# A change to a kernel

A Trainium2 kernel in raw Bass. Each change is traced through the code before it is run; then its result is given, and at the end why.

## The inputs

From the reference program:

~~~python
kernel_name = 'mk_macaron_d1_jaxref_r8_72aaf0'
_drawn_inputs = setup_inputs
def setup_inputs(seed: int=0):
    np.random.seed(seed)
    _w = jnp.asarray
    def _L0_attn_setup():
        import jax, jax.numpy as jnp
        import numpy as np
        N_HEADS = 16
        ROPE_BASE = 10000.0
        def _rope(x):
            B, L, H, Dh = x.shape
            half = Dh // 2
            inv_freq = 1.0 / ROPE_BASE ** (jnp.arange(0, half, dtype=jnp.float32) / half)
            ang = jnp.arange(L, dtype=jnp.float32)[:, None] * inv_freq[None, :]
            cos = jnp.concatenate([jnp.cos(ang), jnp.cos(ang)], axis=-1).astype(x.dtype)
            sin = jnp.concatenate([jnp.sin(ang), jnp.sin(ang)], axis=-1).astype(x.dtype)
            cos = cos[None, :, None, :]
            sin = sin[None, :, None, :]
            x1, x2 = (x[..., :half], x[..., half:])
            rot = jnp.concatenate([-x2, x1], axis=-1)
            return x * cos + rot * sin
        key = jax.random.key(seed)
        k1, k2, k3 = jax.random.split(key, 3)
        B, L, D = (2, 256, 128)
        x = jax.random.normal(k1, (B, L, D), dtype=jnp.float32)
        w_qkv = jax.random.normal(k2, (3 * D, D), dtype=jnp.float32) * D ** (-0.5)
        w_out = jax.random.normal(k3, (D, D), dtype=jnp.float32) * D ** (-0.5)
        return {'x': x, 'w_qkv': w_qkv, 'w_out': w_out}
    _L0_attn_in = _L0_attn_setup()
    def _L0_ffn_setup():
        import jax, jax.numpy as jnp
        import numpy as np
        B, S, D, E, F = (2, 256, 128, 14, 256)
        key = jax.random.key(seed)
        k = jax.random.split(key, 4)
        h = jax.random.normal(k[0], (B, S, D), dtype=jnp.float32)
        router_w = jax.random.normal(k[1], (D, E), dtype=jnp.float32) * 0.02
        w1 = jax.random.uniform(k[2], (E, D, F), dtype=jnp.float32, minval=-1.0, maxval=1.0) * float(np.sqrt(6.0 / D))
        w2 = jax.random.uniform(k[3], (E, F, D), dtype=jnp.float32, minval=-1.0, maxval=1.0) * float(np.sqrt(6.0 / F))
        b1 = jnp.zeros((E, F), dtype=jnp.float32)
        b2 = jnp.zeros((E, D), dtype=jnp.float32)
        return {'h': h, 'router_w': router_w, 'w1': w1, 'b1': b1, 'w2': w2, 'b2': b2}
    _L0_ffn_in = _L0_ffn_setup()
    _d = {'L0_attn_x': _L0_attn_in['x'], 'L0_attn_w_qkv': _L0_attn_in['w_qkv'], 'L0_attn_w_out': _L0_attn_in['w_out'], 'L0_ffn_router_w': _L0_ffn_in['router_w'], 'L0_ffn_w1': _L0_ffn_in['w1'], 'L0_ffn_b1': _L0_ffn_in['b1'], 'L0_ffn_w2': _L0_ffn_in['w2'], 'L0_ffn_b2': _L0_ffn_in['b2']}
    _x0 = _d['L0_attn_x']
    _d['L0_attn_x'] = jax.random.normal(jax.random.fold_in(jax.random.key(seed), 1), (4, 1024, 128), dtype=_x0.dtype)
    del _x0
    return _d
def setup_inputs(seed=0):
    import zlib
    import numpy as np
    out = dict(_drawn_inputs(seed))
    spreads = {'L0_ffn_b1': (0.0, 0.711), 'L0_ffn_b2': (0.0, 0.684)}
    factors = {}
    for name, (base, spread) in spreads.items():
        noise = np.random.default_rng([zlib.crc32(name.encode()), seed]).standard_normal(out[name].shape)
        drawn = base * np.exp(spread * noise) if base else spread * noise
        out[name] = jnp.asarray(drawn.astype(out[name].dtype))
    for name, factor in factors.items():
        out[name] = (out[name] * factor).astype(out[name].dtype)
    return out
~~~

## The kernel

This version passes the check below. Parts that the changes do not touch are left out, as marked.

~~~python
import concourse.bass as bass
from concourse import mybir
from contextlib import ExitStack
FP32 = mybir.dt.float32
BF16 = mybir.dt.bfloat16
ALU = mybir.AluOpType
ACT = mybir.ActivationFunctionType
AX = mybir.AxisListType
P = 128
B, L, D = 4, 1024, 128
H, DH = 16, 8
LT = L // P
HALF = 512
NC = L // HALF
# ... lines 15 to 17 left out
SCALE = float(DH) ** -0.5
STACK = 9 * DH
SHIFT = 96
KROWS = SHIFT + 3
SLOTS = 4
# ... lines 23 to 35 stand in the diff
        self.nc, self.ctx = nc, ctx
    def sb(self, name, shape, dt=FP32):
        return self.ctx.enter_context(self.nc.sbuf_tensor(name, shape, dt))
    def ps(self, name, shape, dt=FP32):
        return self.ctx.enter_context(self.nc.psum_tensor(name, shape, dt))
    def sem(self, name):
        return self.ctx.enter_context(self.nc.semaphore(name))
def over_batches(eng, batch):
    batch(0)
    with eng.Fori(1, B) as b:
        batch(b)
def wait_past(eng, sem, value):
    if not isinstance(value, int) or value > 0:
        eng.wait_ge(sem, value)
def setup_stage(nc, mem, x, w_qkv, w_out, cos, sin, consts):
    m = mem
    s_id = m.sem("identity_made")
    s_ld = m.sem("weights_loaded")
    s_x = m.sem("x_loaded")
    s_tr = m.sem("weights_transposed")
    s_ev = m.sem("weights_copied")
# ... lines 57 to 63 stand in the diff
        def _(sp):
            sp.dma_start(wraw[:, 0:3, :], w_qkv.rearrange("(t p) d -> p t d", p=P)).then_inc(s_ld, 16)
            sp.dma_start(wraw[:, 3, :], w_out).then_inc(s_ld, 16)
            sp.dma_start(m.cos[:, :], cos).then_inc(s_x, 16)
            sp.dma_start(m.sin[:, :], sin).then_inc(s_x, 16)
# ... lines 69 to 77 stand in the diff
            pool.wait_ge(s_id, 1)
            pool.affine_select(out=m.ident[:, :], in_=m.ident[:, :], compare_op=ALU.not_equal, fill=1.0,
                               base=0, pattern=[[-1, P]], channel_multiplier=1).then_inc(s_id, 1)
            pool.wait_ge(s_id, 2)
            pool.tensor_copy(m.ident_bf[:, :], m.ident[:, :]).then_inc(s_id, 1)
# ... lines 83 to 88 left out
            pool.memset(m.ones_bf[:, :], 1.0).then_inc(s_set, 1)
            pool.wait_ge(s_set, 6)
            pool.affine_select(out=m.upper[:, :], in_=m.ones_bf[:, :], compare_op=ALU.is_ge, fill=0.0,
                               base=0, pattern=[[1, P]], channel_multiplier=-1).then_inc(s_set, 1)
# ... lines 93 to 95 left out
        def _(dve):
            dve.memset(m.probs[:, 0, 0, 0:D], 0.0).then_inc(s_zero, 1)
            dve.memset(m.ones[:, :], 1.0)
            dve.memset(m.zeros[:, :], 0.0)
            for s in range(4):
                dve.memset(m.qs[64:96, s, :, :], 0.0)
                dve.memset(m.ks[64:96, s, :, :], 0.0)
                last = dve.memset(m.ks[SHIFT:KROWS, s, :, :], 1.0)
            last.then_inc(s_neg, 1)
            dve.wait_ge(s_ev, 1)
            for half, src, sign in ((0, 1, -1.0), (1, 0, 1.0)):
                for n in range(2):
                    o = m.wrT[:, n, :].rearrange("p (h s d) -> p h s d", s=2, d=DH // 2)[:, :, half, :]
                    i = m.wT[:, n, :].rearrange("p (h s d) -> p h s d", s=2, d=DH // 2)[:, :, src, :]
                    last = dve.tensor_scalar(o, i, sign, None, ALU.mult)
            last.then_inc(s_neg, 1)
            dve.wait_ge(s_neg, 2)
        @block.tensor
        def _(pe):
            pe.wait_ge(s_ld, 32)
            pe.wait_ge(s_id, 2)
            for t in range(4):
                last = pe.transpose(tp[0][:, t * P:(t + 1) * P], wraw[:, t, :], m.ident[:, :])
            last.then_inc(s_tr, 1)
        @block.scalar
        def _(act):
            act.wait_ge(s_tr, 1)
            act.activation(m.wT[:, :, :], tp[0][:, :].rearrange("p (t d) -> p t d", t=4), ACT.Copy).then_inc(s_ev, 1)
            act.wait_ge(s_ev, 1)
def layer_norm_stats(dve, m, stats_done, step):
    for t in range(TILES):
        dve.bn_stats(m.stats[:, t, :], m.x[:, t // LT, t % LT, :]).then_inc(stats_done, 1)
    dve.wait_ge(stats_done, TILES)
    mean0, dev0, mean1, dev1 = (m.stats[:, :, n] for n in (1, 2, 4, 5))
    s, d, v, q = (m.ln_tmp[:, n, :] for n in range(4))
    dve.tensor_tensor(s, mean0, mean1, ALU.add).then_inc(step, 1)
    dve.tensor_tensor(d, mean0, mean1, ALU.subtract).then_inc(step, 1)
    dve.tensor_tensor(v, dev0, dev1, ALU.add).then_inc(step, 1)
    dve.wait_ge(step, 2)
    dve.tensor_tensor(q, d, d, ALU.mult).then_inc(step, 1)
    dve.tensor_scalar(m.mean[:, :], s, 0.5, None, ALU.mult).then_inc(step, 1)
    dve.wait_ge(step, 4)
    dve.scalar_tensor_tensor(out=d, in0=q, scalar=D / 4.0, in1=v, op0=ALU.mult, op1=ALU.add).then_inc(step, 1)
    dve.wait_ge(step, 6)
    dve.tensor_scalar(m.veps[:, :], d, 1.0 / D, EPS, ALU.mult, ALU.add).then_inc(step, 1)
# ... lines 141 to 143 left out
def normalise(dve, m, b, xn, xn_done):
    for i in range(LT):
        t = b * LT + i
        dve.tensor_scalar(xn[:, i, :], m.x[:, b, i, :], m.mean[:, bass.ds(t, 1)], m.rstd[:, bass.ds(t, 1)],
                          ALU.subtract, ALU.mult).then_inc(xn_done, 1)
def ffn_stage(nc, mem, name, w1, b1, w2, b2, router):
    m = mem
    sem = lambda s: m.sem(f"{name}_{s}")
    stats_done, ln_step = sem("stats_done"), sem("ln_step")
# ... lines 153 to 177 stand in the diff
            sp.dma_start(m.router[:, :], router).then_inc(router_loaded, 16)
            sp.dma_start(m.b1_rows[:, :], b1.rearrange("e (c p) -> (e c) p", p=P)).then_inc(bias_loaded, 16)
            sp.dma_start(m.wx[:, :, W1:W1 + F], w1.rearrange("e p f -> p e f")).then_inc(w_loaded, 16)
            for c in range(FC):
# ... lines 182 to 385 stand in the diff
                    t = LT * b + i
                    dve.scalar_tensor_tensor(out=m.x[:, b, i, :], in0=m.rows[:, b, i, :], scalar=m.half_p[:, t:t + 1],
                                             in1=m.x[:, b, i, :], op0=ALU.mult, op1=ALU.add).then_inc(combined, 1)
            dve.wait_ge(combined, TILES)
def project_stage(nc, mem):
# ... lines 391 to 394 left out
    xn_done = m.sem("xn_done")
    xn_turned = m.sem("xn_turned")
# ... lines 397 to 410 left out
    with nc.Block() as block:
        @block.vector
        def _(dve):
            layer_norm_stats(dve, m, stats_done, ln_step)
            dve.wait_ge(rstd_done, 1)
            def batch(b):
                wait_past(dve, xn_turned, NC * b)
                normalise(dve, m, b, m.xn, xn_done)
                for c in range(NC):
                    dve.wait_ge(proj_done, b * NC + c + 1)
                    wait_past(dve, roped, (b * NC + c) * 2)
                    cs = slice(c * HALF, (c + 1) * HALF)
                    for n in range(2):
                        dve.tensor_tensor(m.tcos[:, n, :], banks[c][2 * n], m.cos[:, cs], ALU.mult).then_inc(scaled, 1)
                        dve.tensor_tensor(m.tsin[:, n, :], banks[c][2 * n + 1], m.sin[:, cs], ALU.mult).then_inc(scaled, 1)
                    for n in range(2):
                        dve.wait_ge(scaled, (b * NC + c) * 4 + 2 * n + 2)
                        wait_past(dve, lo_done, (b * NC + c) * 2)
                        dve.tensor_tensor(m.roped[:, n, :], m.tcos[:, n, :], m.tsin[:, n, :], ALU.add).then_inc(roped, 1)
                for c in range(NC):
                    dve.wait_ge(v_done, b * NC + c + 1)
                    dve.tensor_copy(m.v[:, b, 4 * c:4 * c + 4, :], banks[0][c].rearrange("p (t d) -> p t d", d=D)).then_inc(v_kept, 1)
            over_batches(dve, batch)
        @block.tensor
        def _(pe):
            def batch(b):
                for c in range(NC):
                    pe.wait_ge(xn_done, b * LT + 4 * c + 4)
                    wait_past(pe, scaled, b * 8)
                    for t in range(4):
                        last = pe.transpose(m.st[c][:, t * P:(t + 1) * P], m.xn[:, 4 * c + t, :], m.ident[:, :])
                    last.then_inc(xn_turned, 1)
                for c in range(NC):
# ... lines 444 to 446 left out
                    for n in range(2):
                        pe.matmul(banks[c][2 * n], m.wT[:, n, :], m.xnT[:, cs], start=True, stop=True)
                        last = pe.matmul(banks[c][2 * n + 1], m.wrT[:, n, :], m.xnT[:, cs], start=True, stop=True)
                    last.then_inc(proj_done, 1)
                pe.wait_ge(scaled, b * 8 + 4)
                for c in range(NC):
                    for t in range(4):
                        i = 4 * c + t
                        last = pe.matmul(banks[0][c][:, t * P:(t + 1) * P], m.xnT[:, i * P:(i + 1) * P], m.wT[:, 2, :],
# ... lines 456 to 459 left out
        def _(act):
            def batch(b):
                for c in range(NC):
                    act.wait_ge(xn_turned, b * NC + c + 1)
                    wait_past(act, v_done, b * NC)
                    act.activation(m.xnT[:, c * HALF:(c + 1) * HALF], m.st[c][:, :], ACT.Copy).then_inc(xnT_done, 1)
                wait_past(act, stored, b * STORES)
                for c in range(NC):
                    cs = slice(c * HALF, (c + 1) * HALF)
                    for n in range(2):
                        k = 2 * c + n + 1
                        act.wait_ge(roped, b * 4 + k)
                        act.activation(m.parts[:, n, 0, cs], m.roped[:, n, :], ACT.Copy).then_inc(hi_done, 1)
                    for n in range(2):
                        k = 2 * c + n + 1
                        act.wait_ge(rest1, b * 4 + k)
                        act.activation(m.parts[:, n, 1, cs], m.rest[:, n, :], ACT.Copy).then_inc(mid_done, 1)
            over_batches(act, batch)
        @block.gpsimd
        def _(pool):
            layer_norm_roots(pool, m, ln_step, rstd_done)
            def batch(b):
                for c in range(NC):
                    cs = slice(c * HALF, (c + 1) * HALF)
                    for n in range(2):
                        k = 2 * c + n + 1
                        pool.wait_ge(hi_done, b * 4 + k)
                        wait_past(pool, lo_done, b * 4 + 2 * c)
                        pool.tensor_tensor(m.rest[:, n, :], m.roped[:, n, :], m.parts[:, n, 0, cs], ALU.subtract).then_inc(rest1, 1)
                    for n in range(2):
                        k = 2 * c + n + 1
                        pool.wait_ge(mid_done, b * 4 + k)
                        pool.tensor_tensor(m.parts[:, n, 2, cs], m.rest[:, n, :], m.parts[:, n, 1, cs], ALU.subtract).then_inc(lo_done, 1)
# ... lines 493 to 495 left out
            def batch(b):
                sp.wait_ge(lo_done, b * 4 + 4)
                sp.wait_ge(mid_done, b * 4 + 4)
                sp.wait_ge(hi_done, b * 4 + 4)
                for part in range(3):
                    for copy in range(3):
                        sp.dma_start(m.q_store(b, part, copy), m.parts[:, 0, part, :]).then_inc(stored, 16)
                    sp.dma_start(m.k_store(b, part), m.parts[:, 1, part, :]).then_inc(stored, 16)
            over_batches(sp, batch)
            sp.wait_ge(stored, B * STORES)
def attention_stage(nc, mem):
# ... lines 507 to 548 left out
        kind, ahead, j = turn
# ... lines 550 to 569 left out
        kind, ahead, j = turn
# ... lines 571 to 678 left out
    with nc.Block() as block:
# ... lines 680 to 711 left out
        def _(pool):
# ... lines 713 to 716 left out
            def split_maxima(b, u):
                g = NG * b + u
                mx = m.maxima[:, u % 2, :]
# ... lines 720 to 753 left out
def output_stage(nc, mem):
    m = mem
    turned = m.sem("attn_turned")
    kept = m.sem("attnT_kept")
    out_done = m.sem("out_projected")
    added = m.sem("x_added")
    with nc.Block() as block:
        @block.tensor
        def _(pe):
            for b in range(B):
                for c in range(NC):
                    wait_past(pe, kept, NC * b)
                    for t in range(4):
                        last = pe.transpose(m.st[c][:, t * P:(t + 1) * P], m.attn[:, b, 4 * c + t, :], m.ident[:, :])
                    last.then_inc(turned, 1)
                for c in range(NC):
                    pe.wait_ge(kept, NC * b + c + 1)
                    wait_past(pe, added, NC * b)
                    for t in range(4):
                        last = pe.matmul(m.av[c][:, t * P:(t + 1) * P], m.xnT[:, (4 * c + t) * P:(4 * c + t + 1) * P],
                                         m.wT[:, 3, :], start=True, stop=True)
                    last.then_inc(out_done, 1)
        @block.scalar
        def _(act):
            for b in range(B):
                for c in range(NC):
                    act.wait_ge(turned, NC * b + c + 1)
                    wait_past(act, out_done, NC * b)
                    act.activation(m.xnT[:, c * HALF:(c + 1) * HALF], m.st[c][:, :], ACT.Copy).then_inc(kept, 1)
        @block.vector
        def _(dve):
            for b in range(B):
                for c in range(NC):
                    dve.wait_ge(out_done, NC * b + c + 1)
                    xs = m.x[:, b, 4 * c:4 * c + 4, :]
                    dve.tensor_tensor(xs, m.av[c][:, :].rearrange("p (t d) -> p t d", d=D), xs, ALU.add).then_inc(added, 1)
            dve.wait_ge(added, NC * B)
def program(nc, x, w_qkv, w_out, router, w1, b1, w2, b2, cos, sin, consts, out):
    with ExitStack() as ctx:
# ... lines 793 to 807 left out
        m.ident = m.sb("identity", [P, P])
        m.ident_bf = m.sb("identity_bf", [P, P], BF16)
        m.wT = m.sb("w_transposed", [P, 4, D])
        m.wrT = m.sb("w_rotated", [P, 2, D])
        m.cos = m.sb("rope_cos", [P, L])
        m.sin = m.sb("rope_sin", [P, L])
        m.stats = m.sb("ln_stats", [P, TILES, 6])
        m.ln_tmp = m.sb("ln_steps", [P, 4, TILES])
        m.mean = m.sb("ln_mean", [P, TILES])
# ... lines 817 to 823 stand in the diff
        m.vgroup = m.sb("v_group", [P, 2, LT, GH, 32])
        m.maxima = m.sb("maxima", [P, 2, GH * LT])
        m.mneg = m.sb("maxima_negated", [P, GH * LT])
        m.zeros = m.sb("zeros", [P, GH * LT])
# ... lines 828 to 834 stand in the diff
        m.av = [m.ps(f"av{i}", [P, HALF]) for i in range(2)]
        shared = m.sb("shared", [P, SHARED])
        at = [0]
        def take(n):
            at[0] += n
            assert at[0] <= SHARED
            return shared[:, at[0] - n:at[0]]
        m.probs = take(2 * GH * L).rearrange("p (s h t) -> p s h t", s=2, h=GH)
        m.v = take(B * LT * D).rearrange("p (b i d) -> p b i d", b=B, i=LT)
        m.parts = take(3 * L).bitcast(BF16).rearrange("p (n i t) -> p n i t", n=2, i=3)
        m.xn = m.probs[:, 0, 0, :].rearrange("p (i d) -> p i d", d=D)
        m.tcos = m.probs[:, 0, 1, :].rearrange("p (n t) -> p n t", n=2)
        m.tsin = m.probs[:, 0, 2, :].rearrange("p (n t) -> p n t", n=2)
        m.roped = m.probs[:, 0, 3, :].rearrange("p (n t) -> p n t", n=2)
# ... lines 849 to 859 stand in the diff
        m.b1_rows = m.sb("b1_rows", [E * FC, P])
        m.rt = [m.sb(f"routing{i}", [P, TILES, E]) for i in range(5)]
        m.choice = m.sb("choice", [P, TILES, E], BF16)
# ... lines 863 to 872 stand in the diff
        m.block_f = m.sb("block_count", [1, BLOCKS])
# ... lines 874 to 881 stand in the diff
        attention_stage(nc, m)
        output_stage(nc, m)
        ffn_stage(nc, m, "ffn2", w1, b1, w2, b2, router)
        s_out = m.sem("out_stored")
        with nc.Block() as block:
# ... lines 887 to 890 left out
def rope_tables():
    import numpy as np
    half = DH // 2
    inv = (np.float32(1.0) / np.power(np.float32(10000.0), np.arange(half, dtype=np.float32) / np.float32(half))).astype(np.float32)
    ang = (np.arange(L, dtype=np.float32)[:, None] * inv[None, :]).astype(np.float32)
    cos = np.concatenate([np.cos(ang), np.cos(ang)], axis=-1).astype(np.float32).T
    sin = np.concatenate([np.sin(ang), np.sin(ang)], axis=-1).astype(np.float32).T
# ... lines 898 to 904 stand in the diff
    import numpy as _np
    import concourse.bacc as _bacc
    from concourse import mybir as _mybir
    from concourse.bass_utils import run_bass_kernel_spmd as _run
    nc = _bacc.Bacc("TRN2", target_bir_lowering=False, num_devices=1)
    arrays, args = {}, []
    cos, sin = rope_tables()
    given = [(n, inputs[n]) for n in _INS] + [("rope_cos", cos), ("rope_sin", sin), ("shape_constants", shape_constants())]
    for name, a in given:
        a = _np.ascontiguousarray(a)
        arrays[f"in_{name}_dram"] = a
        args.append(nc.dram_tensor(f"in_{name}_dram", a.shape, _mybir.dt.from_np(a.dtype), kind="ExternalInput").ap())
# ... lines 917 to 920 left out
~~~

## The check

Each version is built for the chip and then run in the instruction-level simulator with its race detector on. The run must end, and the outputs must be finite and agree with the reference within bounds. A version can fail by a data race, a semaphore race, a deadlock, NaN or inf, wrong values, a read of memory that it has not written, or a refusal by the build. The simulator fills memory that was never written with NaN and refuses most reads of bytes that still belong to an earlier tile.

## Change 1, to the kernel above

~~~diff
--- before.py
+++ after.py
@@ -23,13 +23,17 @@
 E, F = 14, 256
 FC = F // P
 TILES = B * LT
-BLOCKS = TILES + E - 1
-RING = 3
+HT = TILES // 2
+RING = 5
+HR = -(-(HT + E - 1) // RING)
+ROUNDS = 2 * HR
+BLOCKS = ROUNDS * RING
+HB = BLOCKS // 2
 W1, B1 = 0, F
 W2 = B1 + FC
 B2 = W2 + FC * D
 WX = B2 + D
-assert BLOCKS % RING == 0
+assert HR % 2 == 0
 SHARED = 2 * GH * L + B * LT * D + 3 * L
 class Memory:
     def __init__(self, nc, ctx):
@@ -57,7 +61,7 @@
     s_neg = m.sem("weights_rotated")
     s_set = m.sem("constants_set")
     s_zero = m.sem("zeros_made")
-    wraw = m.sb("w_raw", [P, 4, D])
+    wraw = m.xnT[:, 0:4 * D].rearrange("p (t d) -> p t d", t=4)
     tp = m.st
     with nc.Block() as block:
         @block.sync
@@ -69,9 +73,10 @@
             sp.dma_start(m.x[:, :, :, :], x.rearrange("b (i p) d -> p b i d", p=P)).then_inc(s_x, 16)
             sp.dma_start(m.consts[:, :], consts).then_inc(s_x, 16)
             sp.wait_ge(s_zero, 1)
-            zeros = m.probs[:, 0:1, 0, 0:D].to_broadcast([P, BLOCKS, D])
-            sp.dma_start(m.slots_in.rearrange("n p d -> p n d"), zeros).then_inc(s_x, 16)
-            sp.wait_ge(s_x, 80)
+            zeros = m.probs[:, 0:1, 0, 0:D].to_broadcast([P, HB, D])
+            for h in range(2):
+                sp.dma_start(m.slots_in[h].rearrange("n p d -> p n d"), zeros).then_inc(s_x, 16)
+            sp.wait_ge(s_x, 96)
         @block.gpsimd
         def _(pool):
             pool.memset(m.ident[:, :], 0.0).then_inc(s_id, 1)
@@ -153,25 +158,35 @@
     rstd_done, xn_done = sem("rstd_done"), sem("xn_done")
     router_loaded, bias_loaded, w_loaded = sem("router_loaded"), sem("bias_loaded"), sem("experts_loaded")
     bias_turned, bias_kept = sem("bias_turned"), sem("bias_kept")
-    turned, kept, copied = sem("xn_turned"), sem("xnT_kept"), sem("xn_copied")
+    turned, kept = sem("xn_turned"), sem("xnT_kept")
     logits_done = sem("logits_done")
     r = sem("routing_step")
     exped, prefixed, placed = sem("router_exp"), sem("prefixed"), sem("slots_placed")
-    scattered = sem("rows_scattered")
+    scattered = [sem(f"half{h}_scattered") for h in range(2)]
     gathered = [sem(f"rows_gathered{b}") for b in range(B)]
-    block_loaded = [sem(f"block{i}_loaded") for i in range(RING)]
-    block_stored = [sem(f"block{i}_stored") for i in range(RING)]
+    round_loaded = [sem(f"round{i}_loaded") for i in range(2)]
+    round_stored = [sem(f"round{i}_stored") for i in range(2)]
     block_turned, block_kept = sem("block_turned"), sem("block_kept")
     w_copied = sem("block_weights_copied")
     hidden_done, gelu_done = sem("hidden_done"), sem("gelu_done")
     y_done, y_kept = sem("y_done"), sem("y_kept")
     combined = sem("combined")
-    xs, ys = m.slots_in, m.slots_out
+    CHUNKS = TILES // 4
+    CHOICE, SHIFTED, ROUTING = 5, 6, 23
+    UP, DOWN = 2, 4
     logits = m.av[0][:, 0:TILES * E].rearrange("p (t e) -> p t e", e=E)
-    prefix = m.mx[0][:, 0:TILES * E].rearrange("p (t e) -> p t e", e=E)
-    totals = m.mx[0][:, HALF:HALF + TILES * E].rearrange("p (t e) -> p e t", e=E)
-    own = [m.st[0][:, :], m.st[1][:, :], m.mx[0][:, 0:HALF]]
-    yb = [m.av[0][:, 0:D], m.av[1][:, 0:D], m.mx[1][:, 0:D]]
+    own = [m.st[0][:, :], m.st[1][:, :], m.mx[0][:, 0:HALF], m.mx[0][:, HALF:], m.mx[1][:, 0:HALF]]
+    yb = [m.av[0][:, 0:D], m.av[1][:, 0:D], m.mx[1][:, HALF:HALF + D]]
+    yb = [yb[i % 3] for i in range(RING)]
+    assert len(own) == RING
+    def blocks(eng, step):
+        for k in range(2 * RING):
+            step(k, k)
+        with eng.Fori(1, BLOCKS // (2 * RING)) as it:
+            for i in range(2 * RING):
+                step(it * 2 * RING + i, i)
+    def late(k, n):
+        return not isinstance(k, int) or k >= n
     with nc.Block() as block:
         @block.sync
         def _(sp):
@@ -182,204 +197,226 @@
                 sp.dma_start(m.wx[:, :, W2 + c * D:W2 + (c + 1) * D],
                              w2[:, c * P:(c + 1) * P, :].rearrange("e p d -> p e d")).then_inc(w_loaded, 16)
             sp.dma_start(m.wx[:, :, B2:B2 + D], b2.unsqueeze(0).to_broadcast([P, E, D])).then_inc(w_loaded, 16)
-            sp.wait_ge(scattered, 16 * TILES)
-            def load(j, i):
-                sp.dma_start(m.xblk[:, i, :], xs[j, :, :]).then_inc(block_loaded[i], 16)
-            def store(j, i):
-                sp.wait_ge(y_kept, j + 1)
-                sp.dma_start(ys[j, :, :], m.yblk[:, i, :]).then_inc(block_stored[i], 16)
-            for i in range(RING):
-                load(i, i)
-            with sp.Fori(0, BLOCKS // RING - 1) as it:
-                for i in range(RING):
-                    sp.wait_ge(block_turned, it * RING + i + 1)
-                    load(it * RING + RING + i, i)
-                    store(it * RING + i, i)
-            for i in range(RING):
-                store(BLOCKS - RING + i, i)
-            for i in range(RING):
-                sp.wait_ge(block_stored[i], 16 * (BLOCKS // RING))
+            def load(n):
+                h, at = n // HR, n % HR * RING
+                sp.dma_start(m.xblk[:, n % 2, :, :], m.slots_in[h][at:at + RING, :, :].rearrange("n p d -> p n d"))\
+                    .then_inc(round_loaded[n % 2], 16)
+            sp.wait_ge(scattered[0], 16 * HT)
+            load(0)
+            load(1)
+            for n in range(ROUNDS):
+                if n + 2 < ROUNDS:
+                    if n + 2 == HR:
+                        sp.wait_ge(scattered[1], 16 * HT)
+                    sp.wait_ge(block_turned, RING * (n + 1))
+                    load(n + 2)
+                sp.wait_ge(y_kept, RING * (n + 1))
+                h, at = n // HR, n % HR * RING
+                sp.dma_start(m.slots_out[h][at:at + RING, :, :].rearrange("n p d -> p n d"), m.yblk[:, n % 2, :, :])\
+                    .then_inc(round_stored[n % 2], 16)
+            for i in range(2):
+                sp.wait_ge(round_stored[i], 16 * ROUNDS // 2)
         @block.gpsimd
         def _(pool):
             layer_norm_roots(pool, m, ln_step, rstd_done)
-            def batch(b):
-                pool.wait_ge(xn_done, b * LT + LT)
-                pool.tensor_copy(m.rows[:, b, :, :], m.fxn[:, :, :]).then_inc(copied, 1)
-            over_batches(pool, batch)
-            pool.wait_ge(placed, 1)
-            pool.wait_ge(copied, B)
             for t in range(TILES):
-                pool.indirect_dma_start(xs.rearrange("n p d -> (n p) d"), bass.IndirectOffsetOnAxis(m.slot_i[:, t:t + 1], 0),
-                                        m.rows[:, t // LT, t % LT, :], None).then_inc(scattered, 16)
-            for i in range(RING):
-                pool.wait_ge(block_stored[i], 16 * (BLOCKS // RING))
+                if t % HT == 0:
+                    pool.wait_ge(placed, t // HT + 1)
+                pool.indirect_dma_start(m.slots_in[t // HT].rearrange("n p d -> (n p) d"), bass.IndirectOffsetOnAxis(m.slot_i[:, t:t + 1], 0),
+                                        m.rows[:, t // LT, t % LT, :], None).then_inc(scattered[t // HT], 16)
             for t in range(TILES):
-                pool.indirect_dma_start(m.rows[:, t // LT, t % LT, :], None, ys.rearrange("n p d -> (n p) d"),
+                if t % HT == 0:
+                    for i in range(2):
+                        pool.wait_ge(round_stored[i], 16 * (ROUNDS // 4) * (t // HT + 1))
+                pool.indirect_dma_start(m.rows[:, t // LT, t % LT, :], None, m.slots_out[t // HT].rearrange("n p d -> (n p) d"),
                                         bass.IndirectOffsetOnAxis(m.slot_i[:, t:t + 1], 0)).then_inc(gathered[t // LT], 16)
         @block.scalar
         def _(act):
             act.wait_ge(bias_turned, 1)
             act.activation(m.wx[:, :, B1:B1 + FC], m.av[1][:, 0:E * FC].rearrange("p (e c) -> p e c", c=FC),
                            ACT.Copy).then_inc(bias_kept, 1)
-            def batch(b):
-                for c in range(NC):
-                    act.wait_ge(turned, NC * b + c + 1)
-                    wait_past(act, logits_done, NC * b)
-                    act.activation(m.xnT[:, c * HALF:(c + 1) * HALF], m.st[c][:, :], ACT.Copy).then_inc(kept, 1)
-            over_batches(act, batch)
-            act.wait_ge(r, 6)
-            act.activation(m.rt[3][:, :, :], m.rt[2][:, :, :], ACT.Exp).then_inc(exped, 1)
-            def gelu(j, i):
-                act.wait_ge(hidden_done, j + 1)
+            for h in range(2):
+                for c in range(h * CHUNKS // 2, (h + 1) * CHUNKS // 2):
+                    act.wait_ge(turned, c + 1)
+                    wait_past(act, logits_done, c - 3)
+                    act.activation(m.fxnT[:, c % 4, :], m.st[c % 2][:, :], ACT.Copy).then_inc(kept, 1)
+                act.wait_ge(r, h * ROUTING + SHIFTED)
+                ts = slice(h * HT, (h + 1) * HT)
+                act.activation(m.rt[3][:, ts, :], m.rt[2][:, ts, :], ACT.Exp).then_inc(exped, 1)
+            def gelu(k, i):
+                act.wait_ge(hidden_done, k + 1)
+                if late(k, RING):
+                    act.wait_ge(y_done, k - RING + 1)
                 for c in range(FC):
                     last = act.activation(m.hid[:, i, c, :], own[i][:, P * (c + 1):P * (c + 2)], ACT.Gelu,
                                           bias=m.wblk[:, i, B1 + c:B1 + c + 1])
                 last.then_inc(gelu_done, 1)
-            for i in range(RING):
-                gelu(i, i)
-            with act.Fori(1, BLOCKS // RING) as it:
-                for i in range(RING):
-                    gelu(it * RING + i, i)
+            def step(k, n):
+                act.wait_ge(block_turned, k + 1)
+                act.activation(m.xT[:, n % RING, :], own[n % RING][:, 0:P], ACT.Copy).then_inc(block_kept, 1)
+                if late(k, UP):
+                    gelu(k - UP, (n - UP) % RING)
+            blocks(act, step)
+            for k in range(BLOCKS - UP, BLOCKS):
+                gelu(k, k % RING)
         @block.tensor
         def _(pe):
             pe.wait_ge(bias_loaded, 16)
             pe.transpose(m.av[1][:, 0:E * FC], m.b1_rows[:, :], m.ident[0:E * FC, 0:E * FC]).then_inc(bias_turned, 1)
             pe.wait_ge(router_loaded, 16)
-            def batch(b):
-                for c in range(NC):
-                    pe.wait_ge(xn_done, LT * b + 4 * c + 4)
-                    wait_past(pe, kept, NC * b)
+            def chunk_logits(c):
+                pe.wait_ge(kept, c + 1)
+                for t in range(4):
+                    last = pe.matmul(logits[:, 4 * c + t, :], m.fxnT[:, c % 4, t * P:(t + 1) * P], m.router[:, :],
+                                     start=True, stop=True)
+                last.then_inc(logits_done, 1)
+            for h in range(2):
+                chunks = range(h * CHUNKS // 2, (h + 1) * CHUNKS // 2)
+                for c in chunks:
+                    pe.wait_ge(xn_done, 4 * c + 4)
+                    wait_past(pe, kept, c - 1)
                     for t in range(4):
-                        last = pe.transpose(m.st[c][:, t * P:(t + 1) * P], m.fxn[:, 4 * c + t, :], m.ident[:, :])
+                        last = pe.transpose(m.st[c % 2][:, t * P:(t + 1) * P], m.rows[:, c * 4 // LT, (4 * c + t) % LT, :],
+                                            m.ident[:, :])
                     last.then_inc(turned, 1)
-                for c in range(NC):
-                    pe.wait_ge(kept, NC * b + c + 1)
-                    for t in range(4):
-                        i = 4 * c + t
-                        last = pe.matmul(logits[:, b * LT + i, :], m.xnT[:, i * P:(i + 1) * P], m.router[:, :],
-                                         start=True, stop=True)
-                    last.then_inc(logits_done, 1)
-            over_batches(pe, batch)
-            pe.wait_ge(r, 5)
-            choice = m.choice[:, :, :].rearrange("p t e -> p (t e)")
-            pe.matmul(m.mx[0][:, 0:TILES * E], m.upper[:, :], choice, start=True, stop=True)
-            pe.matmul(m.mx[0][:, HALF:HALF + TILES * E], m.ones_bf[:, :], choice, start=True, stop=True).then_inc(prefixed, 1)
-            def step(k, i, turn, up, down):
-                if turn:
-                    pe.wait_ge(block_loaded[i], 16 * m.round[0] + 16)
-                    if not isinstance(k, int) or k >= RING:
-                        pe.wait_ge(gelu_done, k - RING + 1)
-                    pe.transpose(own[i][:, 0:P], m.xblk[:, i, :], m.ident[:, :]).then_inc(block_turned, 1)
-                if up:
-                    q = (i - 1) % RING
-                    pe.wait_ge(block_kept, k)
-                    pe.wait_ge(w_copied, k)
-                    for c in range(FC):
-                        last = pe.matmul(own[q][:, P * (c + 1):P * (c + 2)], m.wblk[:, q, W1 + c * P:W1 + (c + 1) * P],
-                                         m.xT[:, q, :], start=True, stop=True)
-                    last.then_inc(hidden_done, 1)
-                if down:
-                    q = (i - 2) % RING
-                    pe.wait_ge(gelu_done, k - 1)
-                    if not isinstance(k, int) or k > RING:
-                        pe.wait_ge(y_kept, k - RING)
-                    for c in range(FC):
-                        last = pe.matmul(yb[q], m.hid[:, q, c, :], m.wblk[:, q, W2 + c * D:W2 + (c + 1) * D],
-                                         start=(c == 0), stop=(c == FC - 1))
-                    last.then_inc(y_done, 1)
+                    if c > chunks[0]:
+                        chunk_logits(c - 1)
+                chunk_logits(chunks[-1])
+                pe.wait_ge(r, h * ROUTING + CHOICE)
+                choice = m.choice[:, h * HT:(h + 1) * HT, :].rearrange("p t e -> p (t e)")
+                at = h * HT * E
+                pe.matmul(m.mx[0][:, at:at + HT * E], m.upper[:, :], choice, start=True, stop=True)
+                pe.matmul(m.mx[0][:, HALF + at:HALF + at + HT * E], m.ones_bf[:, :], choice,
+                          start=True, stop=True).then_inc(prefixed, 1)
+            def turn(k, i, first, n):
+                if i == 0:
+                    pe.wait_ge(round_loaded[first], 16 * n + 16)
+                if late(k, RING):
+                    pe.wait_ge(gelu_done, k - RING + 1)
+                pe.transpose(own[i][:, 0:P], m.xblk[:, first, i, :], m.ident[:, :]).then_inc(block_turned, 1)
+            def up(k, i):
+                pe.wait_ge(block_kept, k + 1)
+                pe.wait_ge(w_copied, k + 1)
+                for c in range(FC):
+                    last = pe.matmul(own[i][:, P * (c + 1):P * (c + 2)], m.wblk[:, i, W1 + c * P:W1 + (c + 1) * P],
+                                     m.xT[:, i, :], start=True, stop=True)
+                last.then_inc(hidden_done, 1)
+            def down(k, i):
+                pe.wait_ge(gelu_done, k + 1)
+                if late(k, 2):
+                    pe.wait_ge(y_kept, k - 1)
+                for c in range(FC):
+                    last = pe.matmul(yb[i], m.hid[:, i, c, :], m.wblk[:, i, W2 + c * D:W2 + (c + 1) * D],
+                                     start=(c == 0), stop=(c == FC - 1))
+                last.then_inc(y_done, 1)
+            def step(k, n):
+                turn(k, n % RING, n // RING, k // (2 * RING) if isinstance(k, int) else m.pair[0])
+                if late(k, UP):
+                    up(k - UP, (n - UP) % RING)
+                if late(k, DOWN):
+                    down(k - DOWN, (n - DOWN) % RING)
+            pe.wait_ge(placed, 2)
             for k in range(2 * RING):
-                m.round = [k // RING]
-                step(k, k % RING, True, k >= 1, k >= 2)
-            with pe.Fori(2, BLOCKS // RING) as it:
-                m.round = [it]
-                for i in range(RING):
-                    step(it * RING + i, i, True, True, True)
-            step(BLOCKS, 0, False, True, True)
-            step(BLOCKS + 1, 1, False, False, True)
+                step(k, k)
+            with pe.Fori(1, BLOCKS // (2 * RING)) as it:
+                m.pair = [it]
+                for i in range(2 * RING):
+                    step(it * 2 * RING + i, i)
+            for k in range(BLOCKS, BLOCKS + DOWN):
+                if k < BLOCKS + UP:
+                    up(k - UP, (k - UP) % RING)
+                down(k - DOWN, (k - DOWN) % RING)
         @block.vector
         def _(dve):
             layer_norm_stats(dve, m, stats_done, ln_step)
             dve.wait_ge(rstd_done, 1)
-            def batch(b):
-                wait_past(dve, copied, b)
-                wait_past(dve, turned, NC * b)
-                normalise(dve, m, b, m.fxn, xn_done)
-            over_batches(dve, batch)
-            dve.wait_ge(logits_done, NC * B)
-            T = m.rt
             count = [0]
-            def step(make, *args, **kw):
+            def routing(make, *args, **kw):
                 if count[0]:
                     dve.wait_ge(r, count[0])
                 make(*args, **kw).then_inc(r, 1)
                 count[0] += 1
             def over_e(a):
-                return a.unsqueeze(2).to_broadcast([P, TILES, E])
+                return a.unsqueeze(2).to_broadcast([P, HT, E])
             def over_t(a):
-                return a.unsqueeze(1).to_broadcast([P, TILES, E])
+                return a.unsqueeze(1).to_broadcast([P, HT, E])
             flip = lambda a: a.rearrange("p t e -> p (t e)").rearrange("p (e t) -> p e t", e=E)
-            step(dve.tensor_reduce, m.tmax[:, :], logits, AX.X, ALU.max)
-            step(dve.tensor_tensor, T[0][:, :, :], logits, over_e(m.tmax[:, :]), ALU.is_equal)
-            step(dve.tensor_tensor, T[1][:, :, :], T[0][:, :, :], over_t(m.consts[:, 0:E]), ALU.mult)
-            step(dve.tensor_reduce, m.tfirst[:, :], T[1][:, :, :], AX.X, ALU.max)
-            step(dve.tensor_tensor, m.choice[:, :, :], over_t(m.consts[:, 0:E]), over_e(m.tfirst[:, :]), ALU.is_equal)
-            step(dve.tensor_tensor, T[2][:, :, :], logits, over_e(m.tmax[:, :]), ALU.subtract)
-            dve.wait_ge(prefixed, 1)
-            tot, cum, base = flip(T[0][:, :, :]), flip(T[1][:, :, :]), flip(T[4][:, :, :])
-            step(dve.tensor_copy, tot, totals)
-            step(dve.tensor_tensor_scan, cum.rearrange("p e t -> p (e t)"), m.ones[:, 0:TILES * E],
-                 tot.rearrange("p e t -> p (e t)"), 0.0, ALU.mult, ALU.add)
-            cnt, nb, bend, t1, t2 = (m.per_e[:, n, :] for n in range(5))
-            step(dve.tensor_reduce, cnt, tot, AX.X, ALU.add)
-            step(dve.tensor_tensor, base, cnt.unsqueeze(2).to_broadcast([P, E, TILES]),
-                 m.consts[:, E:E + TILES].unsqueeze(1).to_broadcast([P, E, TILES]), ALU.is_gt)
-            step(dve.tensor_reduce, nb, base, AX.X, ALU.add)
-            step(dve.tensor_tensor_scan, bend, m.ones[:, 0:E], nb, 0.0, ALU.mult, ALU.add)
-            step(dve.tensor_tensor, t1, bend, nb, ALU.subtract)
-            step(dve.scalar_tensor_tensor, out=t2, in0=cum[:, :, TILES - 1], scalar=1.0, in1=cnt, op0=ALU.add, op1=ALU.subtract)
-            step(dve.scalar_tensor_tensor, out=t1, in0=t1, scalar=float(P), in1=t2, op0=ALU.mult, op1=ALU.subtract)
-            step(dve.tensor_tensor, cum, cum, tot, ALU.subtract)
-            step(dve.tensor_tensor, base, cum, t1.unsqueeze(2).to_broadcast([P, E, TILES]), ALU.add)
-            step(dve.tensor_tensor, T[0][:, :, :], prefix, base.rearrange("p e t -> p t e"), ALU.add)
-            step(dve.tensor_tensor, T[1][:, :, :], T[0][:, :, :], m.choice[:, :, :], ALU.mult)
-            step(dve.tensor_reduce, m.slot_f[:, :], T[1][:, :, :], AX.X, ALU.add)
-            dve.wait_ge(r, count[0])
-            dve.tensor_copy(m.slot_i[:, :], m.slot_f[:, :]).then_inc(placed, 1)
-            last_block = m.block_cmp[:, :, :]
-            step(dve.tensor_tensor, last_block, bend[0:1, :].unsqueeze(1).to_broadcast([1, BLOCKS, E]),
-                 m.consts[0:1, E + TILES:E + TILES + BLOCKS].unsqueeze(2).to_broadcast([1, BLOCKS, E]), ALU.is_le)
-            step(dve.tensor_reduce, m.block_f[:, :], last_block, AX.X, ALU.add)
-            step(dve.tensor_scalar, m.block_e[:, :], m.block_f[:, :], float(E - 1), None, ALU.min)
-            dve.wait_ge(exped, 1)
-            step(dve.tensor_reduce, m.psum_e[:, :], T[3][:, :, :], AX.X, ALU.add)
-            step(dve.reciprocal, m.tmax[:, :], m.psum_e[:, :])
-            step(dve.tensor_scalar, m.half_p[:, :], m.tmax[:, :], 0.5, None, ALU.mult)
-            dve.wait_ge(r, count[0])
+            def route(h):
+                ts, bs = slice(h * HT, (h + 1) * HT), slice(h * HB, (h + 1) * HB)
+                T = [a[:, ts, :] for a in m.rt]
+                lg, choice = logits[:, ts, :], m.choice[:, ts, :]
+                tmax, tfirst = m.tmax[:, ts], m.tfirst[:, ts]
+                at = h * HT * E
+                prefix = m.mx[0][:, at:at + HT * E].rearrange("p (t e) -> p t e", e=E)
+                totals = m.mx[0][:, HALF + at:HALF + at + HT * E].rearrange("p (t e) -> p e t", e=E)
+                routing(dve.tensor_reduce, tmax, lg, AX.X, ALU.max)
+                routing(dve.tensor_tensor, T[0], lg, over_e(tmax), ALU.is_equal)
+                routing(dve.tensor_tensor, T[1], T[0], over_t(m.consts[:, 0:E]), ALU.mult)
+                routing(dve.tensor_reduce, tfirst, T[1], AX.X, ALU.max)
+                routing(dve.tensor_tensor, choice, over_t(m.consts[:, 0:E]), over_e(tfirst), ALU.is_equal)
+                assert count[0] == h * ROUTING + CHOICE
+                routing(dve.tensor_tensor, T[2], lg, over_e(tmax), ALU.subtract)
+                assert count[0] == h * ROUTING + SHIFTED
+                dve.wait_ge(prefixed, h + 1)
+                tot, cum, base = flip(T[0]), flip(T[1]), flip(T[4])
+                routing(dve.tensor_copy, tot, totals)
+                routing(dve.tensor_tensor_scan, cum.rearrange("p e t -> p (e t)"), m.ones[:, 0:HT * E],
+                     tot.rearrange("p e t -> p (e t)"), 0.0, ALU.mult, ALU.add)
+                cnt, nb, bend, t1, t2 = (m.per_e[:, h, n, :] for n in range(5))
+                routing(dve.tensor_reduce, cnt, tot, AX.X, ALU.add)
+                routing(dve.tensor_tensor, base, cnt.unsqueeze(2).to_broadcast([P, E, HT]),
+                     m.consts[:, E:E + HT].unsqueeze(1).to_broadcast([P, E, HT]), ALU.is_gt)
+                routing(dve.tensor_reduce, nb, base, AX.X, ALU.add)
+                routing(dve.tensor_tensor_scan, bend, m.ones[:, 0:E], nb, 0.0, ALU.mult, ALU.add)
+                routing(dve.tensor_tensor, t1, bend, nb, ALU.subtract)
+                routing(dve.scalar_tensor_tensor, out=t2, in0=cum[:, :, HT - 1], scalar=1.0, in1=cnt,
+                     op0=ALU.add, op1=ALU.subtract)
+                routing(dve.scalar_tensor_tensor, out=t1, in0=t1, scalar=float(P), in1=t2, op0=ALU.mult, op1=ALU.subtract)
+                routing(dve.tensor_tensor, cum, cum, tot, ALU.subtract)
+                routing(dve.tensor_tensor, base, cum, t1.unsqueeze(2).to_broadcast([P, E, HT]), ALU.add)
+                routing(dve.tensor_tensor, T[0], prefix, base.rearrange("p e t -> p t e"), ALU.add)
+                routing(dve.tensor_tensor, T[1], T[0], choice, ALU.mult)
+                routing(dve.tensor_reduce, m.slot_f[:, ts], T[1], AX.X, ALU.add)
+                dve.wait_ge(r, count[0])
+                dve.tensor_copy(m.slot_i[:, ts], m.slot_f[:, ts]).then_inc(placed, 1)
+                routing(dve.tensor_tensor, m.block_cmp[:, bs, :], bend[0:1, :].unsqueeze(1).to_broadcast([1, HB, E]),
+                     m.consts[0:1, E + HT:E + HT + HB].unsqueeze(2).to_broadcast([1, HB, E]), ALU.is_le)
+                routing(dve.tensor_reduce, m.block_f[:, bs], m.block_cmp[:, bs, :], AX.X, ALU.add)
+                routing(dve.tensor_scalar, m.block_e[:, bs], m.block_f[:, bs], float(E - 1), None, ALU.min)
+                assert count[0] == (h + 1) * ROUTING
+            for h in range(2):
+                for b in range(h * B // 2, (h + 1) * B // 2):
+                    normalise(dve, m, b, m.rows[:, b, :, :], xn_done)
+                dve.wait_ge(logits_done, (h + 1) * CHUNKS // 2)
+                route(h)
             dve.wait_ge(w_loaded, 16 * (2 + FC))
             dve.wait_ge(bias_kept, 1)
-            def turn(k, i):
-                dve.wait_ge(block_turned, k + 1)
-                dve.tensor_copy(m.xT[:, i, :], own[i][:, 0:P]).then_inc(block_kept, 1)
-                if not isinstance(k, int) or k >= RING:
+            dve.wait_ge(r, count[0])
+            def keep(k, n, full):
+                dve.wait_ge(y_done, k + 1)
+                if full is not None:
+                    dve.wait_ge(round_stored[n // RING], full)
+                i = n % RING
+                dve.tensor_tensor(m.yblk[:, n // RING, i, :], yb[i], m.wblk[:, i, B2:B2 + D], ALU.add).then_inc(y_kept, 1)
+            def step(k, n, full):
+                if late(k, RING):
                     dve.wait_ge(y_kept, k - RING + 1)
                 e = dve.value_load(m.block_e[0:1, bass.ds(k, 1)], min_val=0, max_val=E - 1)
-                dve.tensor_copy(m.wblk[:, i, :], m.wx[:, e, :]).then_inc(w_copied, 1)
-            def keep(j, i, full):
-                dve.wait_ge(y_done, j + 1)
-                if full is not None:
-                    dve.wait_ge(block_stored[i], full)
-                dve.tensor_tensor(m.yblk[:, i, :], yb[i], m.wblk[:, i, B2:B2 + D], ALU.add).then_inc(y_kept, 1)
+                dve.tensor_copy(m.wblk[:, n % RING, :], m.wx[:, e, :]).then_inc(w_copied, 1)
+                if late(k, DOWN):
+                    keep(k - DOWN, (n - DOWN) % (2 * RING), full if (n - DOWN) % RING == 0 else None)
             for k in range(2 * RING):
-                turn(k, k % RING)
-                if k >= 2:
-                    keep(k - 2, (k - 2) % RING, 16 if k - 2 >= RING else None)
-            with dve.Fori(2, BLOCKS // RING) as it:
-                for i in range(RING):
-                    turn(it * RING + i, i)
-                    q = (i - 2) % RING
-                    keep(it * RING + i - 2, q, (it - 1) * 16 if q > i else it * 16)
-            keep(BLOCKS - 2, 1, 16 * (BLOCKS // RING - 1))
-            keep(BLOCKS - 1, 2, 16 * (BLOCKS // RING - 1))
+                step(k, k, None)
+            with dve.Fori(1, BLOCKS // (2 * RING)) as it:
+                for n in range(2 * RING):
+                    step(it * 2 * RING + n, n, it * 16)
+            for n in range(2 * RING - DOWN, 2 * RING):
+                keep(BLOCKS - 2 * RING + n, n, None)
+            dve.wait_ge(exped, 2)
+            routing(dve.tensor_reduce, m.psum_e[:, :], m.rt[3][:, :, :], AX.X, ALU.add)
+            routing(dve.reciprocal, m.tmax[:, :], m.psum_e[:, :])
+            routing(dve.tensor_scalar, m.half_p[:, :], m.tmax[:, :], 0.5, None, ALU.mult)
+            dve.wait_ge(r, count[0])
             for b in range(B):
                 dve.wait_ge(gathered[b], 16 * LT)
                 for i in range(LT):
@@ -817,7 +854,11 @@
         m.veps = m.sb("ln_var_eps", [P, TILES])
         m.rstd = m.sb("ln_rstd", [P, TILES])
         m.minus_half = m.sb("minus_half", [P, TILES])
-        m.xnT = m.sb("xn_transposed", [P, L])
+        scratch = m.sb("scratch", [P, 4 * RING * D])
+        m.xnT = scratch[:, 0:L]
+        m.avs = scratch[:, L:2 * L].rearrange("p (c t) -> p c t", c=NC)
+        m.xblk, m.yblk = (scratch[:, n * 2 * RING * D:(n + 1) * 2 * RING * D].rearrange("p (s r d) -> p s r d", s=2, d=D)
+                          for n in range(2))
         m.attn = m.sb("attn_tokens", [P, B, LT, D])
         m.qs = m.sb("q_stacks", [KROWS, SLOTS, GH, L], BF16)
         m.ks = m.sb("k_stacks", [KROWS, SLOTS, GH, L], BF16)
@@ -828,7 +869,6 @@
         m.mrest = m.sb("maxima_rest", [P, GH * LT])
         m.m3 = m.sb("maxima_parts", [P, 3 * GH * LT], BF16)
         m.m3T = m.sb("maxima_rows", [P, 3 * GH * LT], BF16)
-        m.avs = m.sb("av_sums", [P, NC, HALF])
         m.recip = m.sb("sum_recips", [P, LT, GH])
         m.st = [m.ps(f"scores{i}", [P, HALF]) for i in range(2)]
         m.mx = [m.ps(f"turn{i}", [P, L]) for i in range(2)]
@@ -849,11 +889,9 @@
         m.rest = m.probs[:, 1, 0, :].rearrange("p (n t) -> p n t", n=2)
         at[0] = 0
         m.wx = take(E * WX).rearrange("p (e w) -> p e w", e=E)
-        m.fxn = take(LT * D).rearrange("p (i d) -> p i d", d=D)
         m.hid = take(RING * F).rearrange("p (r c t) -> p r c t", r=RING, c=FC)
+        m.fxnT = shared[:, at[0]:at[0] + 4 * HALF].rearrange("p (c t) -> p c t", c=4)
         m.wblk = take(RING * WX).rearrange("p (r w) -> p r w", r=RING)
-        m.xblk = take(RING * D).rearrange("p (r d) -> p r d", r=RING)
-        m.yblk = take(RING * D).rearrange("p (r d) -> p r d", r=RING)
         m.xT = take(RING * P).rearrange("p (r d) -> p r d", r=RING)
         m.rows = m.attn
         m.router = m.sb("router", [P, E])
@@ -863,10 +901,10 @@
         m.ones = m.sb("ones", [P, TILES * E])
         m.ones_bf = m.sb("ones_bf", [P, P], BF16)
         m.upper = m.sb("upper_triangle", [P, P], BF16)
-        m.consts = m.sb("consts", [P, E + TILES + BLOCKS])
+        m.consts = m.sb("consts", [P, E + HT + HB])
         m.tmax = m.sb("logit_max", [P, TILES])
         m.tfirst = m.sb("first_choice", [P, TILES])
-        m.per_e = m.sb("per_expert", [P, 5, E])
+        m.per_e = m.sb("per_expert", [P, 2, 5, E])
         m.slot_f = m.sb("slots", [P, TILES])
         m.slot_i = m.sb("slot_indices", [P, TILES], mybir.dt.uint32)
         m.block_cmp = m.sb("block_compare", [1, BLOCKS, E])
@@ -874,8 +912,8 @@
         m.block_e = m.sb("block_experts", [1, BLOCKS], mybir.dt.int32)
         m.psum_e = m.sb("exp_sums", [P, TILES])
         m.half_p = m.sb("half_probability", [P, TILES])
-        m.slots_in = nc.dram_tensor("slots_in", (BLOCKS, P, D), FP32, kind="Internal").ap()
-        m.slots_out = nc.dram_tensor("slots_out", (BLOCKS, P, D), FP32, kind="Internal").ap()
+        m.slots_in, m.slots_out = ([nc.dram_tensor(f"slots_{way}{h}", (HB, P, D), FP32, kind="Internal").ap() for h in range(2)]
+                                   for way in ("in", "out"))
         setup_stage(nc, m, x, w_qkv, w_out, cos, sin, consts)
         ffn_stage(nc, m, "ffn1", w1, b1, w2, b2, router)
         project_stage(nc, m)
@@ -898,7 +936,7 @@
     return np.tile(cos, (H, 1)), np.tile(sin, (H, 1))
 def shape_constants():
     import numpy as np
-    row = np.concatenate([np.arange(E, 0, -1), np.arange(TILES) * P, np.arange(BLOCKS)]).astype(np.float32)
+    row = np.concatenate([np.arange(E, 0, -1), np.arange(HT) * P, np.arange(HB)]).astype(np.float32)
     return np.tile(row, (P, 1))
 _INS = ["L0_attn_x", "L0_attn_w_qkv", "L0_attn_w_out", "L0_ffn_router_w", "L0_ffn_w1", "L0_ffn_b1", "L0_ffn_w2", "L0_ffn_b2"]
 def kernel(**inputs):
~~~

### Trace

1. Hunks in order.
 - Constants: HT=16, RING=5, HR=ceil(29/5)=6, ROUNDS=12, BLOCKS=60, HB=30.
 - Setup: `wraw` becomes a view of `m.xnT`; two zero-fill DMAs; `s_x` target 96.
 - FFN semaphores: `copied` removed; `scattered[2]`, `round_loaded[2]`, `round_stored[2]` added. `own` has five banks, `yb` three.
 - SP: loads and stores of five blocks.
 - Pool: scatter and gather by half, no row copy.
 - ACT: chunks into `m.fxnT`, the xT copy, gelu two blocks late.
 - PE: routing by half, then turn/up/down at distances 0, 2, 4.
 - DVE: `route(h)`, weight copies, `keep` four blocks late.
 - Memory: `scratch` holds xnT, avs, xblk and yblk; `fxnT` lies over `wblk`; `consts`, `per_e` and the DRAM slot tensors change shape.

2. Constants and setup. HR=6 is even, so the assert passes. The FFN loop makes BLOCKS // 10 = 6 trips of ten. `s_x` gets cos, sin, x, consts (64) plus two zero fills (32), which is 96. `wraw` takes xnT columns 0:512. Setup's transposes read it, ACT waits `s_tr`, and nothing else in setup writes scratch. `consts` has 14+16+30=60 columns, as does `shape_constants`.

3. Shared space. WX=256+2+256+128=642. `probs[:, 0, 3]` needs GH at least 4; GH=4 gives SHARED=8192+4096+3072=15360. Takes: wx 8988, hid to 10268, wblk to 13478, xT to 14118. It fits. `fxnT` covers 10268:12316, inside wblk. Are its readers finished before DVE writes wblk? DVE passes `logits_done` 8 before `route(1)`, and all eight chunks increment it after their matmuls. Closed.

4. SBUF total. GH is in an omitted line, taken as 4 here; scratch is 10240 bytes, equal to the old xnT 4096 + avs 4096 + wraw 2048. Growth: block_cmp 840, block_f and block_e 120, per_e 280, consts -124, so +1116. In bytes: ident through minus_half 13824; scratch 10240; attn 16384; qs and ks 65536; vgroup 8192; maxima, mneg, zeros, mrest, m3, m3T, recip 1152 (assuming mrest, m3, m3T keep their printed shapes). Shared 61440, b1_rows 512, rt 8960, choice 896, router 56, ones 1792, ones_bf and upper 512, consts 240, tmax and tfirst 256, per_e 560, slots 256, block_cmp 3360, block_f/e 480, sums 256, and x 16384. Total 211288. The Trainium skill, "SBUF — State Buffer", gives about 208 KiB usable, so about 1,500 bytes remain. Omitted lines may hold small tensors; that stays an open risk, but no printed line shows an overflow.

5. Routing count. `route` issues tmax 1, equal 2, mult 3, tfirst 4, choice 5, subtract 6, copy 7, scan 8, cnt 9, base 10, nb 11, bend 12, t1 13, t2 14, t1 15, cum 16, base 17, T0 18, T1 19, slot_f 20, and three block steps to 23. The asserts at 5, 6, 23, 28, 29 and 46 hold. cnt is at most 2048, so 16 thresholds suffice. Blocks used are at most 16+13=29 of 30. The largest slot row is below 3840, the rows of one `slots_in[h]`.

6. Chunk phase. Chunk c goes to st[c%2], last used by c-2; PE waits `kept` c-1, which covers 0..c-2. ACT writes fxnT[c%4] after `logits_done` c-3, covering c-4. Last trip c=7: kept 6, logits 4. Can PE write logits of half 1 into av[0] while DVE reads half 0? Chunk 4 waits `xn_done` 20, incremented by normalise of b=2, which follows route(0); its av[0] reads were already waited on through `r`. No.

7. Prefix bank mx[0]. Half 1 writes columns 224:448 of the two halves with start=True. `pe.wait_ge(r, 28)` follows step 18 of route(0), so no DVE read of the banks is live. "PSUM — Partial Sum Buffer" in the Trainium skill says start clears bits rather than data, and every product here is a single matmul. The slices are safe.

8. ACT exp. Half 0 waits r 6 and half 1 waits 29. It reads rt[2] and writes rt[3] on its own tiles; route(1) touches the other tiles. The final reduce waits `exped` 2. Chunk 3's ACT copy needs nothing from r, so there is no cycle.

9. Scatter. DVE writes rows, PE reads them and increments logits, DVE waits, then `placed`. Pool waits placed 1 at t=0 and 2 at t=16. Each `scattered[h]` gets 16 DMAs and SP waits the full 256. SP waits `scattered[1]` before load(6), the first load from slots_in[1].

10. Rounds in. Load(n+2) reuses xblk[n%2] after `block_turned` 5(n+1). PE waits `round_loaded[first]` 16*pair+16: round 0 16, round 7 pair 3 64, round 11 pair 5 96. Could two loads fill one count? Load n+2 starts only after PE has turned round n, hence after load n arrived in full. Ordered.

11. Block ring. PE turn(k) waits gelu_done k-4, so own[k%5] is free of block k-5. up waits block_kept and w_copied for its block, so ACT has left the bank. xT slot: before copying k, ACT waited hidden_done k-2 in gelu(k-3) at step k-1, which covers k-5. gelu(k) waits y_done k-4, freeing hid. wblk(k) waits y_kept k-4, freeing the weights and the bias gelu read. In the loop, n=0 gives (0-2)%5=3, matching block 10it-2.

12. yb. The pattern is 0,1,2,0,1, then 0,1,2. Blocks 3 and 5 share bank av[0] at distance 2; does the wait reach that far? down(5) waits y_kept 4, so block 3 is kept. Blocks 4 and 5 use av[1] and av[0]. yb[2] sits in the second bank of mx[1], own[4] in the first. av[0] logits and mx[0] prefixes were last read before `placed` 2, which PE waits for. No bank meets two engines.

13. yblk and stores. In Fori, `full` applies at n=4 (block 10it, slot 0) and n=9 (block 10it+5, slot 1), with value 16*it. Block 10 needs 16 (round 0 stored); block 30 needs 48 (rounds 0,2,4); block 55 needs 80 (1,3,5,7,9). Each later store follows the keep that waited for the earlier one, so increments on one semaphore are serial. The tail keeps 56..59, whose slot was checked at 55.

14. Gather. Half 0 waits 48 on each, meaning rounds 0..5, exactly slots_out[0]. Half 1 waits 96. The last SP wait is 16*12//2=96. The two halves are separate DRAM tensors, so early gathers do not meet later stores. rows of half 0 were scattered before load(0). Each gathered[b] gets 8 DMAs, 128.

15. Deadlock. PE step k needs gelu(k-5) from ACT step k-3, copy k-2, gelu(k-4) from ACT step k-2, weights k-2 from DVE step k-2, and keep(k-6) from the same step. Each rests on PE work of step k-1 or earlier, except copy k-2 which rests on turn k-2. keep(10) at DVE step 14 needs store 0; SP needs block_turned 5 and y_kept 5, reached at step 8. SP at n=4 also waits scattered[1], which Pool issues independently. At the end PE runs up(58), up(59), down(56..59), and ACT gelu(59) waits y_done 55, met at PE step 58.

16. Aliases across stages. FFN no longer touches xnT or avs. xblk and yblk overlay them, but all loads are consumed and all stores waited before the block ends. avs starts at column 1024, clear of xnT. `m.block_e` is read after `dve.wait_ge(r, count[0])`, and index 59 is in bounds. Unused slots hold the zero fill, or finite rows in ffn2.

17. Weighing. No fault follows from the printed lines. The riskiest new access is the yblk rewrite across rounds, closed by `dve.wait_ge(round_stored[n // RING], full)`; next is fxnT under wblk, closed by the `logits_done` wait. The remaining doubt is the narrow SBUF margin and the omitted allocations. The forecast is a pass.

Verdict before the run: it passes the check (chance of passing: 84 in 100).

### Result

The version passed the check.

## Why change 1 passed

A near version failed with a data race:

~~~text
PsumBankConflict: PSUM bank conflict (core 0): PE WRITE(turn0) and the earlier DVE READ(turn0) both use PSUM bank 2, partitions 0-31, and nothing orders them: the earlier instruction is DVE instruction #132 and engine PE is only synchronized with DVE instructions through #119.
Prior Instruction I-1079 : DVE TensorTensor wait:S[ffn1_routing_step]>=40 out=[dt.float32@routing0_set+224:[[448, 128], [1, 224]]] in=[dt.float32@turn0_set+224:[[1024, 128], [1, 224]], dt.float32@routing4_set+224:[[448, 128], [1, 16], [16, 14]]] op=AluOpType.add  update:S[ffn1_routing_step]++1
[cut]
~~~

From that version to this one (the hunks that bear on the fault; 9 others are left out):

~~~diff
--- before.py
+++ after.py
@@ -313,4 +316,5 @@
                 if late(k, DOWN):
                     down(k - DOWN, (n - DOWN) % RING)
+            pe.wait_ge(placed, 2)
             for k in range(2 * RING):
                 step(k, k)
~~~

The weak point is the hand-over of bank `turn0` from routing to the block loop. `own[2]` is `m.mx[0][:, 0:HALF]`, the bank that holds `prefix`. Blocks of half 0 may load once `scattered[0]` is full, while DVE is still in `route(1)`. PE's last routing wait is `pe.wait_ge(r, h * ROUTING + CHOICE)`, 28 for half 1. The `prefix` read is step 41.

`pe.wait_ge(placed, 2)` before the first `step(k, k)` closes this. DVE makes that increment after `dve.wait_ge(r, count[0])` at 43, so the read has finished.

The near version lacks the line. Its message names DVE #132, `routing_step>=40`, reading `turn0_set+224` and adding `routing4`, which is `routing(dve.tensor_tensor, T[0], prefix, ...)` of half 1. PE is synchronized only through #119. The PE instruction is not printed; likely it is the transpose of block 2 into `own[2][:, 0:P]`.

The columns differ (0:128 against 224:448). The deciding rule is the Trainium skill's "PSUM — Partial Sum Buffer": two engines must not access one bank and quadrant together. The message applies it as a bank conflict. The nine hunks that are left out are not printed, and their effects were not run separately.

On a chip. No chip run of this version is shown, and a pass in the simulator leaves that open.

The trace in hindsight. The forecast was right. Step 12 decided it: prefixes "were last read before `placed` 2, which PE waits for".

Step 2 is false in "The FFN loop makes BLOCKS // 10 = 6 trips": there are six groups, one unrolled, and `Fori(1, 6)` makes five.

Step 15 is false in "except copy k-2 which rests on turn k-2": turn k-2 is work of PE step k-2, so it is no exception.

Step 17 ranked the `yblk` rewrite as riskiest and left out the `placed` wait, the place where the near version broke.

Step 4 recounts to 211288 bytes; it rested on omitted GH and omitted allocations. The result settles that space doubt for the build.

To carry over. When a pipeline may start on half the data while routing of the other half still reads PSUM, compare each reused bank's last read with the highest semaphore value the new writer has waited for, by bank and not by column.
